# A change to a kernel

A Trainium2 kernel in raw Bass. Each change is traced through the code before it is run; then its result is given, and at the end why.

## The inputs

From the reference program:

~~~python
kernel_name = 'mk_adaln_d2_jaxref_r4_f7faf7'
~~~

The reference program's inputs, by name, type and shape:

~~~text
L0_attn_x: float32 [8, 512, 256]
L0_attn_Wqkv: float32 [768, 256]
L0_attn_Wproj: float32 [256, 256]
L0_attn_bproj: float32 [256]
L0_ffn_centroids: float32 [8, 256]
L0_ffn_ln_g: float32 [8, 256]
L0_ffn_ln_b: float32 [8, 256]
L0_ffn_w1: float32 [8, 1024, 256]
L0_ffn_b1: float32 [8, 1024]
L0_ffn_w2: float32 [8, 256, 1024]
L0_ffn_b2: float32 [8, 256]
L0_c: float32 [8, 256]
L0_wmod: float32 [256, 1536]
L1_attn_Wq: float32 [256, 256]
L1_attn_Wk: float32 [256, 256]
L1_attn_Wv: float32 [256, 256]
L1_attn_Wfc: float32 [256, 256]
L1_ffn_Wg: float32 [256, 8]
L1_ffn_W1: float32 [8, 256, 512]
L1_ffn_W2: float32 [8, 512, 256]
L1_c: float32 [8, 256]
L1_wmod: float32 [256, 1536]
~~~

## The kernel

This version passes the check below. Parts that the changes do not touch are left out, as marked.

~~~python
from contextlib import ExitStack
import numpy as np
import concourse.bass as bass
from concourse import mybir
ALU = mybir.AluOpType
ACT = mybir.ActivationFunctionType
AX = mybir.AxisListType
F32 = mybir.dt.float32
I32 = mybir.dt.int32
U32 = mybir.dt.uint32
P = 128
B, S, D = 8, 512, 256
# ... lines 13 to 15 left out
C = D // P
H, HD = 16, 16
E = 8
F0, F1 = 1024, 512
NTILE = NT + E - 1
CAP = T // E
DEEP = 6
# ... lines 23 to 29 left out
    before = -1.0 * (p[:, None] >= p[None, :])
# ... lines 31 to 41 left out
def two_layer_kernel(nc, a):
    ctx = ExitStack()
    with ctx:
# ... lines 45 to 53 left out
        vs = sbuf("vs", TB * C * 4 * 33)
# ... lines 55 to 61 left out
        mv = sbuf("mv", TB * 2)
        rstd = sbuf("rstd", TB)
        small = sbuf("small", 96)
        extra = sbuf("extra", 4 * P)
# ... lines 66 to 69 left out
        psall = ctx.enter_context(nc.psum_tensor("psall", [P, 8 * 512], F32))
# ... lines 71 to 75 left out
        vs4 = vs[:, :].rearrange("p (k q n) -> p k q n", k=TB, n=33)
        ident, before, ones, blocks = (cst[:, i * P:(i + 1) * P] for i in range(4))
# ... lines 78 to 88 left out
        class Carve:
            def __init__(self, region):
                self.region, self.at = region, 0
            def __call__(self, cols, dt=F32):
                ap = self.region[:, self.at:self.at + cols]
                self.at += cols
                assert self.at <= self.region.shape[1], self.at
# ... lines 96 to 191 left out
        kvm = [extra[:, c * PW:(c + 1) * PW] for c in range(C)]
        den_sb = extra[:, 3 * P:3 * P + TB * H]
# ... lines 194 to 196 left out
        stat_sets = [(st[:, :], mv[:, :], rstd[:, :])] + [
# ... lines 198 to 203 left out
        def hold_clock(eng, times, b_idle=ps[7][:, 0:P]):
# ... lines 205 to 215 left out
        def batch_steps(stages, last_stages=None):
            for s in range(B + AFTER_H):
                for lag, stage in last_stages if last_stages and s >= B + AFTER_O - 1 else stages:
                    if 0 <= s - lag < B:
                        stage(s - lag)
        def wait_some(eng, s, count, each=1):
# ... lines 222 to 226 left out
        def load_w2(eng, e, count=1):
# ... lines 228 to 277 left out
        def attn0_vector(eng):
# ... lines 279 to 281 left out
            ch.put(eng.memset(vs[:, :], 1.0))
# ... lines 283 to 291 left out
            def gather_moments(which):
# ... lines 293 to 296 left out
                last.then_inc(ev[f"mv{which}"], 1)
# ... lines 298 to 315 left out
            def phi_k(k):
                def stage(b):
                    eng.wait_ge(ev["ek"], b * TB + (k + 1))
                    eng.scalar_tensor_tensor(fk3[:, k, :], fk3[:, k, :], 1.0, ps[k % 2][:, 0:D], ALU.min, ALU.add).then_inc(ev["phik"], 1)
                return stage
# ... lines 321 to 351 left out
            def norm_h(b):
# ... lines 353 to 356 left out
                for half in range(2):
                    tiles = (2 * half, 2 * half + 1)
# ... lines 359 to 368 left out
            def norm_rows(b):
# ... lines 370 to 375 left out
            def add_half(b, half):
                eng.wait_ge(ev["pr"], b + 1 + half)
                eng.wait_ge(ev["pre"], 3 * b + 3)
                xh = x3[:, b * TB + 2 * half:b * TB + 2 * half + 2, :]
                eng.tensor_tensor(xh, ps[4 + half][:, :].rearrange("p (k d) -> p k d", d=D), xh, ALU.add).then_inc(ev["pa"], 1)
            def stats_half(b, half):
                st_, mv_, _ = stat_sets[1]
                eng.wait_ge(ev["pa"], b + 1 + half)
                for k in (2 * half, 2 * half + 1):
                    last = eng.bn_stats(st_[:, 6 * k:6 * k + 6], x3[:, b * TB + k, :])
                ch.do(last)
                for k in (2 * half, 2 * half + 1):
                    last = eng.bn_aggr(mv_[:, 2 * k:2 * k + 2], st_[:, 6 * k:6 * k + 6])
                last.then_inc(ev["mv2"], 1)
            def norm_half(b, half):
# ... lines 391 to 393 left out
                eng.wait_ge(ev["rs2"], b + 1 + half)
                eng.wait_ge(ev["oT"], b + 1)
                tiles = (2 * half, 2 * half + 1)
# ... lines 397 to 420 left out
            batch_steps([(AFTER_O, divide), (AFTER_H, norm_h), (AFTER_N, turn_mean_x), (AFTER_N, first_mods), (AFTER_QKV, phi_q), (AFTER_QKV, second_mods),
                         (AFTER_QKV, phi_k(0)), (AFTER_QKV, phi_k(1)), (AFTER_H, stats_h), (AFTER_O, add_attention), (AFTER_O, stats_sum),
                         (AFTER_QKV, phi_k(2)), (AFTER_O, gather_sum), (AFTER_QKV, phi_k(3)), (AFTER_H, norm_rows), (AFTER_QKV, mask_kv),
# ... lines 424 to 453 left out
        def attn0_scalar(eng):
# ... lines 455 to 458 left out
            def rstd_of(which, seen):
                _, mv_, rs_ = stat_sets[which - 1]
                def stage(b):
                    eng.wait_ge(ev[f"mv{which}"], seen(b))
                    var = mv_.rearrange("p (k s) -> p k s", s=2)[:, :, 1]
                    ch_ln.do(eng.activation(rs_, var, ACT.Ln, bias=eps_t[:, :]))
                    eng.activation(rs_, rs_, ACT.Exp, scale=-0.5).then_inc(ev[f"rs{which}"], 1)
                return stage
# ... lines 467 to 494 left out
            def keep_kv(k):
                def stage(b):
                    eng.wait_ge(ev["kv"], b * TB + (k + 1))
                    if k == 0:
                        wait_some(eng, ev["kvo"], b)
                        wait_some(eng, ev["oT"], b)
                    eng.activation(vs4[:, k, :, 0:32], ps[k % 2][:, D:2 * D].rearrange("p (q n) -> p q n", n=32), ACT.Copy)
                    eng.activation(fk3[:, k, :], ps[k % 2][:, 0:D], ACT.Exp)
                    eng.activation(ps[k % 2][:, 0:D], ps[k % 2][:, 0:D], ACT.Relu).then_inc(ev["ek"], 1)
                return stage
# ... lines 505 to 534 left out
            def rstd_half(b, half):
                _, mv_, rs_ = stat_sets[1]
                tiles = slice(2 * half, 2 * half + 2)
                eng.wait_ge(ev["mv2"], b + 1 + half)
                ch_ln.do(eng.activation(rs_[:, tiles], mv_.rearrange("p (k s) -> p k s", s=2)[:, tiles, 1], ACT.Ln, bias=eps_t[:, :]))
                eng.activation(rs_[:, tiles], rs_[:, tiles], ACT.Exp, scale=-0.5).then_inc(ev["rs2"], 1)
            def copy_half(b, half):
                eng.wait_ge(ev["hTT"], b + 1 + half)
                eng.wait_ge(ev["aff"], scored(b - 1))
                eng.activation(fq3[:, :, half * D:(half + 1) * D], ps[half][:, :].rearrange("p (c n) -> p c n", c=C), ACT.Copy).then_inc(ev["hTc"], 1)
# ... lines 545 to 570 left out
        def attn0_tensor(eng):
# ... lines 572 to 590 left out
            def kv_proj(tiles):
                def stage(b):
                    for k in tiles:
                        if k >= 2:
                            eng.wait_ge(ev["phik"], b * TB + (k - 1))
                        elif k == 0:
                            wait_some(eng, ev["key"], b - 2)
                        for c in range(C):
                            last = eng.matmul(ps[k % 2][:, :], h0T[:, c, k * P:(k + 1) * P], wqkv[:, c, D:3 * D], start=c == 0, stop=c == C - 1)
                        last.then_inc(ev["kv"], 1)
                return stage
# ... lines 602 to 619 left out
            def turn(src, at, b, ready, done, parts=1):
                for k in range(TB):
                    if k % (TB // parts) == 0:
                        eng.wait_ge(ev[ready], b * parts + (k * parts // TB + 1))
                    for c in range(C):
                        last = eng.transpose(ps[at + c][:, k * P:(k + 1) * P], src[:, k, c * P:(c + 1) * P], ident)
# ... lines 626 to 664 left out
            def project_half(b, half):
                eng.wait_ge(ev["oTc"], b + 1)
                eng.wait_ge(ev["pre"], 3 * b + 1)
                for k in (2 * half, 2 * half + 1):
# ... lines 669 to 672 left out
            def turn_half(b, half):
                eng.wait_ge(ev["key"], b)
                eng.wait_ge(ev["h"], 2 * b + 1 + half)
                for k in (2 * half, 2 * half + 1):
                    for c in range(C):
                        last = eng.transpose(ps[half][:, (2 * c + k % 2) * P:(2 * c + k % 2 + 1) * P], h_rows(b)[:, k, c * P:(c + 1) * P], ident)
                last.then_inc(ev["hTT"], 1)
            def score_half(b, half):
                eng.wait_ge(ev["hTc"], b + 1 + half)
                for k in (2 * half, 2 * half + 1):
                    for c in range(C):
                        last = eng.matmul(ps[0][:, k * E:(k + 1) * E], fq3[:, c, k * P:(k + 1) * P], cent[:, c, :], start=c == 0, stop=c == C - 1)
                if half:
# ... lines 686 to 706 left out
        cv = Carve(vs)
        onehot, eqx, rank = (cv(NT * E) for _ in range(3))
        cv = Carve(extra)
        incl, tmp = cv(NT * E), cv(NT * E)
        cmp = vs[:, NT * E:NT * E + (NTILE + 1) * E]
# ... lines 712 to 718 left out
        assert cr.at <= NT * D - NT * P
        cr.at = NT * D - NT * P
# ... lines 721 to 753 left out
            prefix_dve(eng, ch, p_pre, 2 * layer + 1)
            total = incl.rearrange("p (e t) -> p e t", e=E)[:, :, NT - 1]
            ch.do(eng.tensor_scalar(cnt_i, total, float(P - 1), None, ALU.add))
            ch.do(eng.tensor_scalar(cnt_i, cnt_i, 7, None, ALU.arith_shift_right))
            ch.do(eng.tensor_copy(tiles_f, cnt_i))
            ch.do(eng.tensor_tensor_scan(tiles_incl, ones[:, 0:E], tiles_f, 0.0, ALU.mult, ALU.add))
            ch.do(eng.tensor_tensor(tiles_f, tiles_incl, tiles_f, ALU.subtract))
            ch.do(eng.tensor_scalar(tiles_f, tiles_f, float(P), None, ALU.mult))
            ch.do(eng.tensor_tensor(te(rank), te(rank), bc_mid(tiles_f, NT), ALU.add))
            ch.do(eng.tensor_tensor(rank, rank, onehot, ALU.mult))
            ch.do(eng.tensor_reduce(amin, te(rank), AX.X, ALU.add))
        def invert_dve(eng, ch, layer):
            ch.do(eng.tensor_copy(slot_n, amin))
            ch.do(eng.tensor_scalar(low_i, slot_n, P - 1, None, ALU.bitwise_and))
            ch.do(eng.tensor_copy(low_f, low_i))
            ch.do(eng.tensor_tensor(base_f, amin, low_f, ALU.subtract))
            for n in range(0, NT, NT // LOW_PART):
                part = slice(n, n + NT // LOW_PART)
                if layer == 0 and n >= NT // 2:
                    eng.wait_ge(s_fin, 16 * (2 + 2 * (B - 2 + (2 if n > NT // 2 else 1))))
                ch.put(eng.tensor_tensor(tile_hot[:, part], bc_last(base_f[:, part], NTILE), bc_mid(tile_at, NT // LOW_PART), ALU.is_equal))
                eng.tensor_tensor(low_hot[:, part, :], bc_mid(count, NT // LOW_PART), bc_last(low_f[:, part], P), ALU.is_equal)
                ch.sync()
                pair = [P, NT // LOW_PART, NTILE, 2]
                eng.tensor_tensor(held[:, part], tile_hot[:, part].unsqueeze(3).broadcast_to(pair),
                                  tw3[:, part].unsqueeze(2).broadcast_to(pair), ALU.mult).then_inc(p_low, 1)
            ch.do(eng.tensor_tensor(te(cmp), bc_last(tile_no, E), bc_mid(tiles_incl, NTILE + 1), ALU.is_ge))
            ch.do(eng.tensor_reduce(texp_f, te(cmp), AX.X, ALU.add))
            ch.do(eng.tensor_scalar(tile_expert[:, :], texp_f, float(E - 1), None, ALU.min))
        def invert_pe(eng, layer):
            for t in range(NT):
                if t % (NT // LOW_PART) == 0:
                    eng.wait_ge(p_low, layer * LOW_PART + t * LOW_PART // NT + 1)
                last = eng.matmul(ps[2][:, 0:2 * NTILE], low_hot[:, t, :], held[:, t].rearrange("p n w -> p (n w)"), start=t == 0, stop=t == NT - 1)
            return last
        def keep_tokens(eng, ch):
            pairs = ps[2][:, 0:2 * NTILE].rearrange("p (n w) -> p n w", w=2)
            ch.put(eng.tensor_copy(slot_w[:, :], pairs[:, :, 1]))
            eng.tensor_scalar(tok_i[:, :], pairs[:, :, 0], float(T), None, ALU.add).then_inc(p_tok, 1)
            ch.sync()
        p_one, p_pre, p_exp, p_low, p_inv, p_tok = (sem("p_" + n) for n in "one pre exp low inv tok".split())
        cx = Carve(x)
        cx.at = DEEP * 3 * D
        wqkv1 = cx(C * 3 * D).rearrange("p (c n) -> p c n", c=C)
        b2bc = cx(E * D).rearrange("p (e d) -> p e d", e=E)
        cr = Carve(vs)
        cr.at = 3 * NT * E
        g0T = cr(C * E).rearrange("p (c e) -> p c e", c=C)
        be0T = cr(C * E).rearrange("p (c e) -> p c e", c=C)
        b1T = cr(F0 // P * E).rearrange("p (f e) -> p f e", e=E)
        def plan0_sync(eng):
            eng.wait_ge(ev["aff"], scored(B - 1))
            load_w2(eng, 3)
            load_w2(eng, 5, 3)
            eng.wait_ge(s_fin, 16 * (2 + 2 * B))
            eng.dma_start(g0T, a["ln_gT"]).then_inc(s_bias, 16)
            eng.dma_start(be0T, a["ln_bT"]).then_inc(s_bias, 16)
            eng.dma_start(b1T, a["b1T"]).then_inc(s_bias, 16)
            eng.dma_start(b2bc, a["b2"].unsqueeze(0).broadcast_to([P, E, D])).then_inc(s_bias, 16)
        def plan0_vector(eng):
            ch = dve["chain"]
            eng.wait_ge(ev["key"], B)
            choose(eng, ch).then_inc(p_one, 1)
            turn_mean(eng, B)
            ch.put(eng.tensor_copy(tw3[:, :, 0], token_less_all))
            eng.wait_ge(p_exp, 1)
            ch.do(eng.tensor_scalar(weight, weight, 1.0, None, ALU.add))
            ch.do(eng.reciprocal(weight, weight))
            place(eng, ch, 0)
            eng.wait_ge(s_fin, 16 * (2 + 2 * (B - 2)))
            invert_dve(eng, ch, 0)
            eng.wait_ge(p_inv, 1)
            keep_tokens(eng, ch)
        def plan0_tensor(eng):
            hold_clock(eng, 8)
            eng.wait_ge(p_one, 1)
            prefix_pe(eng, onehot, p_pre)
            hold_clock(eng, 30)
            invert_pe(eng, 0).then_inc(p_inv, 1)
        s_in = [sem(f"s_in{i}") for i in range(DEEP)]
# ... lines 834 to 843 stand in the diff
                    if not isinstance(i, int) or 0 <= at - lag < count:
                        stage(Tile(i, at - lag))
            for at in range(head):
                step(0, at)
            turns = (count - head) // DEEP
            with eng.Fori(0, turns) as i:
                for k in range(DEEP):
                    step(i, head + k)
            for at in range(head + DEEP * turns, count + max(lag for lag, _ in stages)):
                step(0, at)
# ... lines 854 to 859 stand in the diff
            hidT = [cv(nf * P) for _ in range(2)]
# ... lines 861 to 867 stand in the diff
            head = 7
            def expert_of(eng, t):
                return eng.value_load(tile_expert[0:1, bass.ds(t.j, 1)], min_val=0, max_val=E - 1)
            def on_sync(eng):
                eng.wait_ge(p_tok, layer + 1)
                eng.wait_ge(e_["tin"], 3)
                waits(eng, "sync")
                for par in range(2):
                    eng.wait_ge(s_st[par], 16 * ((NTILE + 1 - par) // 2))
            def on_gpsimd(eng):
                eng.wait_ge(p_tok, layer + 1)
                def fetch_rows(j):
                    wait_some(eng, e_["sum"], j - DEEP + 1)
                    eng.indirect_dma_start(xin[j % DEEP], None, src_d, bass.IndirectOffsetOnAxis(tok_i[:, j:j + 1].bitcast(U32), 0),
                                           bounds_check=T, oob_is_err=False).then_inc(s_in[j % DEEP], 16)
                def put_rows(j):
                    eng.wait_ge(e_["out" if normed else "sum"], j + 1)
                    eng.indirect_dma_start(dst_d, bass.IndirectOffsetOnAxis(tok_i[:, j:j + 1].bitcast(U32), 0), fout[j % 2], None,
                                           bounds_check=T - 1, oob_is_err=False).then_inc(s_st[j % 2], 16)
                for s in range(NTILE + DEEP):
                    if s < NTILE:
                        fetch_rows(s)
                    if s >= DEEP:
                        put_rows(s - DEEP)
            def on_tensor(eng):
                waits(eng, "tensor")
# ... lines 894 to 902 stand in the diff
                def up(t):
                    eng.wait_ge(e_["inT"], t.j + 1)
                    eng.wait_ge(e_["w"], t.j + (2 if t.after(1) else 1))
                    if t.after(2):
                        eng.wait_ge(e_["act"], t.j - 1)
                    for f in range(nf):
                        if t.static and t.j == 1 and f == nf // 2:
                            eng.wait_ge(e_["w"], 3)
                        for c in range(C):
                            last = eng.matmul(b_up[t.par][f // 4][:, (f % 4) * P:(f % 4 + 1) * P], w_now[:, c, f * P:(f + 1) * P],
                                              inT[t.par][:, c * P:(c + 1) * P], start=c == 0, stop=c == C - 1)
                        if t.static and t.j == 0 and f == nf // 2 - 1:
                            last.then_inc(e_["half"], 1)
                    last.then_inc(e_["up"], 1)
                def down(t):
                    e = expert_of(eng, t)
                    eng.wait_ge(e_["act"], t.j + 1)
                    if not t.after(1):
                        waits(eng, "down")
                    if t.after(2):
                        eng.wait_ge(e_["sum"], t.j - 1)
                    for f in range(nf):
                        last = eng.matmul(b_dn[t.par][:, 0:D], hidT[t.par][:, f * P:(f + 1) * P],
# ... lines 926 to 942 stand in the diff
                    if t.after(2):
                        eng.wait_ge(e_["dn"], t.j - 1)
                    settle(eng)
                    hidden_act(eng, e, hidT[t.par], b_up[t.par]).then_inc(e_["act"], 1)
                def rstd(t):
                    _, mv_, rs_ = ln[t.par]
                    eng.wait_ge(e_["mv"], t.j + 1)
# ... lines 950 to 958 stand in the diff
                        eng.wait_ge(e_["half"], 1)
                        settle(eng)
                        first = slice(0, nf * P // 2)
                        eng.tensor_copy(w_now[:, :, first], w_up[:, bass.ds(e, 1)].rearrange("p o c n -> p (o c) n")[:, :, first]).then_inc(e_["w"], 1)
                    if t.after(1):
                        eng.wait_ge(e_["up"], t.j)
                    settle(eng)
                    w_of_e = w_up[:, bass.ds(e, 1)].rearrange("p o c n -> p (o c) n")
                    part = slice(nf * P // 2 if t.static and t.j == 1 else 0, nf * P)
                    eng.tensor_copy(w_now[:, :, part], w_of_e[:, :, part]).then_inc(e_["w"], 1)
                def out_rows(t):
                    total = fout[t.par][:, wide - D:wide]
                    ffn = b_dn[t.par][:, 0:D]
                    if normed:
                        e = expert_of(eng, t)
                    eng.wait_ge(e_["dn"], t.j + 1)
                    eng.wait_ge(s_in[t.slot], (t.rounds + 1 + rounds_before[t.slot]) * 16)
                    if t.after(2):
                        eng.wait_ge(s_st[t.par], t.pairs * 16)
                    settle(eng)
                    if normed:
                        eng.tensor_tensor(total, ffn, bias_row(e), ALU.add).then_inc(e_["b"], 1)
                        eng.wait_ge(e_["b"], t.j + 1)
                        settle(eng)
                        ffn = total
                    eng.scalar_tensor_tensor(total, ffn, slot_w[:, bass.ds(t.j, 1)], xin[t.slot][:, 2 * D:], ALU.mult, ALU.mult).then_inc(e_["y"], 1)
                    eng.wait_ge(e_["y"], t.j + 1)
                    eng.tensor_tensor(total, total, xin[t.slot][:, D:2 * D], ALU.add).then_inc(e_["sum"], 1)
                    if normed:
                        st_, mv_, _ = ln[t.par]
                        eng.wait_ge(e_["sum"], t.j + 1)
                        settle(eng)
                        eng.bn_stats(st_, total).then_inc(e_["bs"], 1)
                        eng.wait_ge(e_["bs"], t.j + 1)
                        settle(eng)
                        eng.bn_aggr(mv_, st_).then_inc(e_["mv"], 1)
                def norm_rows(t):
# ... lines 996 to 1002 stand in the diff
            if who == "sync":
                eng.dma_start(wqkv1, a["wqkv1"]).then_inc(s_wa, 16)
                for k in range(TB):
                    eng.dma_start(wfc[k * 32:(k + 1) * 32].rearrange("r j n -> r (j n)"), a["wfc"]).then_inc(s_wa, 16)
                eng.dma_start(wg, a["wg"]).then_inc(s_wa, 16)
            elif who in ("vector", "scalar"):
                eng.wait_ge(s_bias, 64)
                if who == "vector":
                    eng.wait_ge(s_w1, 16)
            elif who == "down":
                eng.wait_ge(s_w2, 16 * W2_LOADS)
        def prep0(eng, e, dst, bank):
            for c in range(C):
                last = eng.activation(dst[:, c * P:(c + 1) * P], bank[:, c * P:(c + 1) * P], ACT.Identity,
                                      scale=g0T[:, c, bass.ds(e, 1)], bias=be0T[:, c, bass.ds(e, 1)])
            return last
        def relu0(eng, e, dst, banks):
            for f in range(F0 // P):
                last = eng.activation(dst[:, f * P:(f + 1) * P], banks[f // 4][:, (f % 4) * P:(f % 4 + 1) * P], ACT.Relu,
                                      bias=b1T[:, f, bass.ds(e, 1)])
            return last
        def bias0(e):
            return b2bc[:, bass.ds(e, 1), :].rearrange("p o d -> p (o d)")
        w_at = Carve(rows)
        w_at.at = 2 * D + C * F0 + 2 * F0 + 2 * 2 * D
        wfc = w_at(H // 2 * D).rearrange("p (j n) -> p j n", j=H // 2)
        wg = w_at(C * E).rearrange("p (c e) -> p c e", c=C)
        f0_sync, f0_gpsimd, f0_tensor, f0_scalar, f0_vector = expert_stage(0, "f0", cv, Carve(x), fin_d[0], nx_d, [0] * DEEP, wlo[:, :].rearrange("p (e c n) -> p e c n", e=E, c=C),
                     whi[:, :].rearrange("p (e f n) -> p e f n", e=E, n=D), F0 // P, prep0, relu0, bias0, waits0)
        GR = P // 8
        QD = 32
        HH = H // 2
        VW = 2 * HD
        cv = Carve(whi)
        zqk = [cv(P * H).rearrange("p (t h) -> p t h", h=H) for _ in range(2)]
        zk = [cv(P * H).rearrange("p (t h) -> p t h", h=H) for _ in range(2)]
        ebd = [cv(GR * P).rearrange("p (g n) -> p g n", g=GR) for _ in range(2)]
        sc = [cv(GR * 32).rearrange("p (g n) -> p g n", n=32) for _ in range(3)]
        oT = cv(HH * P).rearrange("p (j t) -> p j t", j=HH)
        h1 = [rows[:, i * D:(i + 1) * D] for i in range(2 + TB)]
        yb = cv(TB * D).rearrange("p (k d) -> p k d", d=D)
        cw = Carve(wlo)
        vp = [cw(HD + TB * GR * VW) for _ in range(3)]
        hT = [cw(C * S).rearrange("p (c n) -> p c n", c=C) for _ in range(2)]
        n1 = [cw(D) for _ in range(4)]
        vrow = [cw(D) for _ in range(2)]
        h1T = [cw(D) for _ in range(2 + TB)]
        mod3 = [cw(3 * D).rearrange("p (j d) -> p j d", d=D) for _ in range(2)]
        xr = [cw(TB * D).rearrange("p (k d) -> p k d", d=D) for _ in range(3)]
        mx1 = [cw(GR) for _ in range(2)]
        rs1 = [cw(GR) for _ in range(2)]
        ln2 = [(small[:, o:o + 6], small[:, o + 6:o + 8], small[:, o + 8:o + 9]) for o in range(0, 9 * (2 + TB), 9)]
        FIRST_LAST = NT - TB
        LAST = range(FIRST_LAST, NT)
        def one_of(two_and_last, t):
            return two_and_last[t % 2 if t < FIRST_LAST else 2 + t - FIRST_LAST]
        b_s = psall[:, 0:4 * 512].rearrange("p (g n) -> p g n", g=GR)
        b_y = [ps[k][:, 0:D] for k in range(TB)]
        b_qk = [ps[4], ps[5]]
        b_T = ps[6][:, 0:D]
        b_h = [bank[:, 0:D] for bank in (ps[6], ps[6], ps[4], ps[5], ps[1], ps[2])]
        b_lg = [bank[:, D:D + E] for bank in (ps[6], ps[6], ps[4], ps[5], ps[1], ps[2])]
        b_pv, b_v = ps[7][:, 0:D], ps[7][:, D:2 * D]
        v_d = nc.dram_tensor("v_turn", [NT, P, D], F32).ap()
        LAG_N, LAG_V, LAG_VST, LAG_QK, LAG_VLD, LAG_S = 2, 3, 4, 6, 7, 10
        LAG_MX, LAG_EX, LAG_ET, LAG_PV, LAG_Y = 11, 12, 13, 14, 15
        LAG_XLD, LAG_ROW, LAG_X, LAG_H = 14, 16, 19, 20
        def tile_steps(stages, project_steps=None):
            for s in range(NT + LAG_Y):
                for lag, stage in project_steps if project_steps and (s - LAG_Y) % TB == TB - 1 else stages:
                    if 0 <= s - lag < NT:
                        stage(s - lag)
        def done_by(t, lag, other, steps_ago=0):
            return min(max(t + lag - other - steps_ago + 1, 0), NT)
        names = "nT hT v ve qk qke ss comp msk mx sub ex sm mul et pv oT y ya xa mv2 rs2 h tH h1T lg key"
        c_ = {n: sem("c_" + n) for n in names.split()}
        s_n1 = [sem(f"s_n1{i}") for i in range(4)]
        s_hst = [sem(f"s_hst{i}") for i in range(2)]
        s_x1 = [sem(f"s_x1{i}") for i in range(2)]
        s_vst = [sem(f"s_vst{i}") for i in range(2)]
# ... lines 1083 to 1086 left out
        with nc.Block() as block:
# ... lines 1088 to 1165 left out
            def _(eng):
# ... lines 1167 to 1198 left out
                def stats_sum(t):
                    eng.wait_ge(c_["xa"], t + 1)
                    ln = one_of(ln2, t)
                    ch.do(eng.bn_stats(ln[0], xr[t // TB % 3][:, t % TB, :]))
                    eng.bn_aggr(ln[1], ln[0]).then_inc(c_["mv2"], 1)
                def norm2(t):
                    m3 = mod3[t // TB % 2]
                    h, (_, mean, rstd) = one_of(h1, t), one_of(ln2, t)
# ... lines 1207 to 1211 left out
                    eng.scalar_tensor_tensor(h, h, rstd, m3[:, 2, :], ALU.mult, ALU.add).then_inc(c_["h"], 1)
# ... lines 1213 to 1221 left out
            def _(eng):
# ... lines 1223 to 1226 left out
                def rstd2(t):
                    ln = one_of(ln2, t)
# ... lines 1229 to 1231 left out
                    eng.activation(ln[2], ln[1][:, 1:2], ACT.Ln, bias=eps_t[:, :]).then_inc(s_l, 1)
                    eng.wait_ge(s_l, t + 1)
                    eng.activation(ln[2], ln[2], ACT.Exp, scale=-0.5).then_inc(c_["rs2"], 1)
# ... lines 1235 to 1252 left out
                def compact(quads, done):
                    def stage(t):
                        eng.wait_ge(c_["ss"], t + 1)
                        wait_some(eng, c_["et"], t - 2)
                        for q in quads:
                            rows_q = slice(32 * q, 32 * q + 32)
                            last = eng.activation(sc[t % 3][rows_q], b_s[rows_q, :, 32 * q:32 * q + 32], ACT.Copy)
                        if done:
                            last.then_inc(c_["comp"], 1)
                    return stage
# ... lines 1263 to 1294 left out
            def _(eng):
# ... lines 1296 to 1326 left out
                def project(t):
                    if t % TB == TB - 1:
                        eng.wait_ge(c_["oT"], t + 1)
                        wait_some(eng, c_["comp"], done_by(t, LAG_Y, LAG_S, 1))
                        for j in range(HH):
                            for k in range(TB):
                                at = slice(k * QD, (k + 1) * QD)
                                last = eng.matmul(b_y[k], oT[at, j, :], wfc[at, j, :], start=j == 0, stop=j == HH - 1)
# ... lines 1335 to 1343 left out
                def weigh(t):
# ... lines 1345 to 1349 left out
                    for g in range(4):
                        for half in range(2):
                            for k in range(TB):
                                cell = (k * GR + 4 * p + g) * VW
                                v_at = slice(cell, cell + VW) if half else slice(cell + HD, cell + HD + VW)
                                e8 = ebd[t % 2][:, 4 * k + g, :].rearrange("p (t h) -> p t h", h=H)
                                last = eng.matmul(b_pv[k * QD:(k + 1) * QD, g * 8 * HH:(g + 1) * 8 * HH], vp[b % 3][:, v_at],
                                                  e8[:, :, half * HH:(half + 1) * HH], start=half == 0, stop=half == 1)
# ... lines 1358 to 1365 left out
                def scores(t):
# ... lines 1367 to 1371 left out
                    for g in range(4):
                        for k in range(TB):
                            at, tok = slice(k * QD, k * QD + HD), slice(32 * p + 8 * g, 32 * p + 8 * g + 8)
                            last = eng.matmul(b_s[:, 4 * k + g, :], zqk[b % 2][at, tok, :].rearrange("p t h -> p (t h)"),
                                              zk[b % 2][at, tok, :].rearrange("p t h -> p (t h)"), start=True, stop=True)
# ... lines 1377 to 1404 left out
        f1_sync, f1_gpsimd, f1_tensor, f1_scalar, f1_vector = expert_stage(1, "f1", Carve(rows), Carve(x), fin_d[1], a["out"],
                     [(NTILE - slot + DEEP - 1) // DEEP for slot in range(DEEP)], wlo[:, 0:8192].rearrange("p (e c n) -> p e c n", e=E, c=C),
# ... lines 1407 to 1522 left out
def kernel(L0_attn_x, L0_attn_Wqkv, L0_attn_Wproj, L0_attn_bproj, L0_ffn_centroids, L0_ffn_ln_g, L0_ffn_ln_b,
# ... lines 1524 to 1531 left out
    def turned(w):
        return np.swapaxes(np.asarray(w), -1, -2)
    def by_head(wq, wk):
        return np.concatenate([turned(w).reshape(D, H, HD) for w in (wq, wk)], 2).reshape(D, 2 * D)
    arrays = {
        "x": np.asarray(L0_attn_x).reshape(T, D),
        "wqkv0": k_major(turned(L0_attn_Wqkv)),
        "wproj0": k_major(turned(L0_attn_Wproj)),
        "bproj": np.asarray(L0_attn_bproj),
        "cent": k_major(turned(L0_ffn_centroids)),
        "ln_gT": k_major(turned(L0_ffn_ln_g)),
        "ln_bT": k_major(turned(L0_ffn_ln_b)),
        "w1": k_major(turned(L0_ffn_w1)).reshape(P, -1),
        "b1T": k_major(turned(L0_ffn_b1)),
        "w2": k_major(turned(L0_ffn_w2)).reshape(P, -1),
        "b2": np.asarray(L0_ffn_b2),
        "cT": np.stack([k_major(turned(L0_c)), k_major(turned(L1_c))], 1).reshape(P, -1),
        "wmod": np.stack([k_major(L0_wmod), k_major(L1_wmod)], 1),
        "wqkv1": np.concatenate([k_major(w) for w in (by_head(L1_attn_Wq, L1_attn_Wk), turned(L1_attn_Wv))], 2),
        "wfc": turned(L1_attn_Wfc).reshape(2, H // 2, HD, D).transpose(0, 2, 1, 3).reshape(2 * HD, -1),
# ... lines 1552 to 1566 left out
~~~

## The check

Each version is built for the chip and then run in the instruction-level simulator with its race detector on. The run must end, and the outputs must be finite and agree with the reference within bounds. A version can fail by a data race, a semaphore race, a deadlock, NaN or inf, wrong values, a read of memory that it has not written, or a refusal by the build. The simulator fills memory that was never written with NaN and refuses most reads of bytes that still belong to an earlier tile.

## Change 1, to the kernel above

~~~diff
--- before.py
+++ after.py
@@ -834,10 +834,12 @@
         class Tile:
             def __init__(self, i, at):
                 self.j, self.par, self.pairs = i * DEEP + at, at % 2, i * (DEEP // 2) + at // 2
-                self.slot, self.rounds = at % DEEP, i + at // DEEP
+                self.slot, self.rounds, self.odd_slot = at % DEEP, i + at // DEEP, at // 2 % 3
                 self.static = isinstance(i, int)
             def after(self, n):
                 return not self.static or self.j >= n
+            def by_blocks(self):
+                return self.par == 1 and self.after(3)
         def pipeline(eng, stages, head, count=NTILE):
             def step(i, at):
                 for lag, stage in stages:
@@ -854,6 +856,8 @@
         def expert_stage(layer, tag, cv, cx, src_d, dst_d, rounds_before, w_up, w_down, nf, prep_in, hidden_act, bias_row, waits):
             normed = bias_row is not None
             wide = 2 * D if normed else D
+            turned = [vs[:, i * D:(i + 1) * D] for i in range(2)] + [extra[:, 0:D]]
+            ahead = 2 if normed else 0
             xin = [cx(3 * D) for _ in range(DEEP)]
             inT = [cv(D) for _ in range(2)]
             w_now = cv(C * nf * P).rearrange("p (c n) -> p c n", c=C)
@@ -861,7 +865,7 @@
             fout = [cv(wide) for _ in range(2)]
             ln = [(small[:, o:o + 6], small[:, o + 6:o + 8], small[:, o + 8:o + 9]) for o in (0, 9)]
             nbank = nf * P // 512
-            names = "tin inT w half up act dn y sum" + (" b bs mv ln rs out" if normed else "")
+            names = "tin inT w half up act dn y sum" + (" tb b bs mv ln rs out" if normed else "")
             e_ = {n: sem(f"{tag}_{n}") for n in names.split()}
             s_st = [sem(f"{tag}_st{i}") for i in range(2)]
             b_in, b_up, b_dn = ps[0], [ps[1:1 + nbank], ps[3:3 + nbank]], ps[5:7]
@@ -894,9 +898,11 @@
                 hold_clock(eng, 25)
                 eng.wait_ge(p_tok, layer + 1)
                 def turn_in(t):
+                    if normed and t.by_blocks():
+                        return
                     eng.wait_ge(s_in[t.slot], (t.rounds + 1 + rounds_before[t.slot]) * 16)
                     if t.after(1):
-                        eng.wait_ge(e_["inT"], t.j)
+                        eng.wait_ge(e_["inT"], t.j - 1 if normed and t.after(2) else t.j)
                     for c in range(C):
                         last = eng.transpose(b_in[:, c * P:(c + 1) * P], xin[t.slot][:, c * P:(c + 1) * P], ident)
                     last.then_inc(e_["tin"], 1)
@@ -926,17 +932,23 @@
                                           w_down[:, bass.ds(e, 1), f, :].rearrange("p o n -> p (o n)"),
                                           start=f == 0, stop=f == nf - 1)
                     last.then_inc(e_["dn"], 1)
-                pipeline(eng, [(0, turn_in), (1, up), (2, down)], head)
+                pipeline(eng, [(ahead, turn_in), (ahead + 1, up), (ahead + 2, down)], head)
             def on_scalar(eng):
                 eng.wait_ge(p_tok, layer + 1)
                 waits(eng, "scalar")
                 def act_in(t):
                     e = expert_of(eng, t)
-                    eng.wait_ge(e_["tin"], t.j + 1)
+                    blocks_in = normed and t.by_blocks()
+                    if blocks_in:
+                        eng.wait_ge(e_["tb"], t.pairs)
+                    elif normed and t.after(2):
+                        eng.wait_ge(e_["tin"], t.pairs + 2)
+                    else:
+                        eng.wait_ge(e_["tin"], t.j + 1)
                     if t.after(2):
                         eng.wait_ge(e_["up"], t.j - 1)
                     settle(eng)
-                    prep_in(eng, e, inT[t.par], b_in).then_inc(e_["inT"], 1)
+                    prep_in(eng, e, inT[t.par], turned[t.odd_slot] if blocks_in else b_in).then_inc(e_["inT"], 1)
                 def act_hidden(t):
                     e = expert_of(eng, t)
                     eng.wait_ge(e_["up"], t.j + 1)
@@ -950,9 +962,25 @@
                     eng.activation(rs_, mv_[:, 1:2], ACT.Ln, bias=eps_t[:, :]).then_inc(e_["ln"], 1)
                     eng.wait_ge(e_["ln"], t.j + 1)
                     eng.activation(rs_, rs_, ACT.Exp, scale=-0.5).then_inc(e_["rs"], 1)
-                pipeline(eng, ([(3, rstd)] if normed else []) + [(0, act_in), (1, act_hidden)], head)
+                pipeline(eng, ([(ahead + 3, rstd)] if normed else []) + [(ahead, act_in), (ahead + 1, act_hidden)], head)
             def on_vector(eng):
                 waits(eng, "vector")
+                def turn_blocks(half):
+                    def stage(t):
+                        if not t.by_blocks():
+                            return
+                        if half == 0:
+                            eng.wait_ge(s_in[t.slot], (t.rounds + 1 + rounds_before[t.slot]) * 16)
+                            if t.after(7):
+                                eng.wait_ge(e_["inT"], t.j - 5)
+                        to = turned[t.odd_slot].rearrange("p (c i t) -> p c i t", c=C, i=4)
+                        rows_in = xin[t.slot][:, 0:D].rearrange("p (c q d) -> p c q d", c=C, q=4)
+                        for i in (2 * half, 2 * half + 1):
+                            for q in range(4):
+                                last = eng.transpose(to[32 * q:32 * q + 32, :, i, :], rows_in[32 * i:32 * i + 32, :, q, :])
+                        if half:
+                            last.then_inc(e_["tb"], 1)
+                    return stage
                 def fetch_weights(t):
                     e = expert_of(eng, t)
                     if t.static and t.j == 1:
@@ -996,7 +1024,10 @@
                     _, mv_, rs_ = ln[t.par]
                     eng.wait_ge(e_["rs"], t.j + 1)
                     eng.tensor_scalar(fout[t.par][:, 0:D], fout[t.par][:, D:2 * D], mv_[:, 0:1], rs_, ALU.subtract, ALU.mult).then_inc(e_["out"], 1)
-                pipeline(eng, [(0, fetch_weights)] + ([(3, norm_rows)] if normed else []) + [(2, out_rows)], head)
+                if normed:
+                    pipeline(eng, [(ahead, fetch_weights), (0, turn_blocks(0)), (1, turn_blocks(1)), (ahead + 3, norm_rows), (ahead + 2, out_rows)], head)
+                else:
+                    pipeline(eng, [(0, fetch_weights), (2, out_rows)], head)
             return on_sync, on_gpsimd, on_tensor, on_scalar, on_vector
         cv = Carve(rows)
         def waits0(eng, who):
~~~

### Trace

1. The hunks in order.
- Tile: adds `odd_slot = at // 2 % 3` and `by_blocks()` (odd tiles from 3 on).
- expert_stage: adds `turned`, three 256-column buffers over vs[0:256], vs[256:512] and extra[0:256], and `ahead` (2 for layer 0, 0 for layer 1).
- names: adds semaphore `tb`, normed only.
- turn_in: skips block tiles, and changes its `inT` wait that guards b_in = ps[0].
- on_tensor pipeline: lags become 2, 3, 4.
- act_in: waits on `tb` or on a new `tin` count, and reads `turned` or ps[0]. Scalar lags move by `ahead`.
- on_vector: adds turn_blocks, 32x32 transposes from xin to turned, incrementing `tb`. The normed vector pipeline is re-lagged.

2. Sizes. NT = 32, NTILE = 39, DEEP = 6, head = 7, turns = 32 // 6 = 5. The Fori covers steps 7 to 36. Layer 0's largest lag is 5, so the tail runs steps 37 to 43 and reaches tile 38. Step 7 passes Tile(i, at) with at from 2 (lag 5) to 7 (lag 0). `after(n)` is true in the loop. Dynamic turn_in and act_in start at tile 5, so all special cases below that stay static. Down starts at tile 3, so `waits(eng, "down")` still happens in the static head. The re-lagging closes.

3. Do the new indices follow j? j // 2 = 3i + at // 2, so `odd_slot` is (j // 2) % 3: tiles 3, 5, 7, 9 get slots 1, 2, 0, 1. Tile 9 reuses tile 3's buffer and waits `inT >= 4`, which is act_in(3) done. Tile 7 waits inT >= 2 for a first use. Reuse is closed by `eng.wait_ge(e_["inT"], t.j - 5)`.

4. `tb` count: tile 3 is the first increment, and `t.pairs` = 1; tile 5 gives 2; tile 37 gives 18. It matches.

5. `tin` count: turn_in runs for 0, 1, 2, 4, 6, giving counts 1, 2, 3, 4, 5. act_in(2) waits pairs + 2 = 3, act_in(4) waits 4, act_in(6) waits 5. Tiles 0 and 1 wait 1 and 2. It matches. on_sync's `wait_ge(e_["tin"], 3)` is reachable through tile 2.

6. Is the single bank ps[0] still guarded between its users? Writers are turn_in(0), (1), (2), (4), (6). The reader is act_in on scalar, which raises inT by one per tile.
- turn_in(1): `after(1)`, not `after(2)`, waits inT >= 1. act_in(0) has read the bank.
- turn_in(2): `after(2)` is true, so it waits inT >= 2 - 1 = 1. The previous contents are tile 1's, whose reader act_in(1) raises inT to 2.
- turn_in(4): waits inT >= 3; the previous user is tile 2, whose reader gives 3. Right.
- turn_in(6): waits 5, previous user tile 4 gives 5. Right.
Only tile 2 is one short: the skip of odd tiles begins at 3, but the weaker wait begins at 2.

7. Does another wait on the tensor queue cover tile 2? Step 3 issues turn_in(1), up(0). Step 4 issues turn_in(2), then up(1), down(0). up(0) waits `e_["inT"], 1` and `e_["w"], 1`. w = 1 comes from vector's fetch_weights(0), which has no wait on scalar's act_in. s_in[2] comes from gpsimd's fetch_rows(2), whose `sum` wait count is -3, so it carries nothing. up(1), which waits inT >= 2, comes after turn_in(2).

8. Does the scalar side give an order? act_in(1) waits tin >= 2 and has no `up` wait. It issues before act_hidden(0). No tensor instruction before turn_in(2) waits on anything act_in(1) or later raises: down(0), which waits `act`, is issued after. So turn_in(2)'s transposes into ps[0][:, 0:256] and prep0's activation reads of `bank[:, c * P:(c + 1) * P]` for tile 1 are unordered. On values, up(0)'s 16 matmuls give act_in(1) some time, so the numbers may come out right, but nothing enforces it. The Trainium skill's PSUM page says a TensorE write and a ScalarE read of one bank and quadrant at once raise PSUM_COLLISION, and that PSUM must be guarded by semaphore per bank.

9. Remaining: do `turned` buffers hit live data? vs[0:256] is onehot, vs[256:512] is eqx and part of cmp (256..576), extra[0:256] is incl. The biases g0T, be0T, b1T sit at vs 768..864 and are untouched. The printed readers of the planning data are vector, earlier in its chain, and prefix_pe, which p_pre orders before place's later steps. No fault here.

10. Is the block transpose right? `to[32q+d, c, i, t]` receives `rows_in[32i+t, c, q, d]`, which is column c*128 + 32i + t of partition 32q + d: the same layout as the PE transposes. Each is SBUF to SBUF in 32x32 blocks, one input, which VectorE has.

11. xin reuse: fetch_rows(j) waits sum >= j - 5, which out_rows(j-6) raises, later on the vector queue than both halves of turn_blocks(j-6) and, through `dn`, after PE's turn_in.

12. Deadlock? At step s vector waits s_in for tile s. Its fetch needs sum >= s - 5, and out_rows(s-6) ran in vector step s - 2. The preceding put_rows(s-7) needs out = s - 6, from norm_rows(s-7) in vector step s - 2. inT >= s - 5 needs act_in(s-6). All are earlier.

13. Weighing: indices, counts, buffers and layout hold. The one fault is turn_in(2) waiting inT >= 1 where tile 1's read needs 2. No path orders the ps[0] write against act_in(1), on any schedule, and a race detector should report it early in layer 0's expert stage. The forecast is a data race on PSUM bank 0.

Verdict before the run: it fails with a data race (chance of passing: 7 in 100).

### Result

The version failed with a data race.

~~~text
PsumBankConflict: PSUM bank conflict (core 0): PE WRITE(psall) and the earlier Activation READ(psall) both use PSUM bank 0, partitions 0-31, and nothing orders them: the earlier instruction is Activation instruction #277 and engine PE is only synchronized with Activation instructions through #275.
Prior Instruction I-4289 : ACT Activation out=[dt.float32@rows_set+384:[[8192, 128], [1, 128]]] in=[dt.float32@psall_set+128:[[4096, 128], [1, 128]], dt.float32@vs_set:R[Activation_tmp_4281][[1056, 128], [1, 1]], dt.float32@vs_set:R[Activation_tmp_4287][[1056, 128], [1, 1]], 0] func=ActivationFunctionType.Identity  update:S[f0_inT]++1
Current Instruction I-8045 :  PE Matmult wait:S[f0_inT]>=1 out=[dt.float32@psall_set:[[4096, 128], [1, 128]]] in=[dt.float32@cst_set:[[1135, 128], [1, 128]], dt.float32@x_set+1536:[[8192, 128], [1, 128]]] start_tensor_calc=True stop_tensor_calc=True is_transpose=True tile_size=(128, 128) tile_position=(0, 0) 
~~~

## Trying a fix

Steps 6 to 8 found it. The read at `psall_set+128` filling `rows_set+384` is `act_in(1)`'s second half, Activation #277. The PE write reads `x_set+1536`, `xin[2]`: `turn_in(2)`. Its `f0_inT>=1` covers only through #275; tile 2 needs 2, so the weaker wait must begin at tile 3.

~~~diff
--- before.py
+++ after.py
@@ -903,5 +903,5 @@
                     eng.wait_ge(s_in[t.slot], (t.rounds + 1 + rounds_before[t.slot]) * 16)
                     if t.after(1):
-                        eng.wait_ge(e_["inT"], t.j - 1 if normed and t.after(2) else t.j)
+                        eng.wait_ge(e_["inT"], t.j - 1 if normed and t.after(3) else t.j)
                     for c in range(C):
                         last = eng.transpose(b_in[:, c * P:(c + 1) * P], xin[t.slot][:, c * P:(c + 1) * P], ident)
~~~

Tile 2 now waits for `inT` at 2, which `act_in(1)` raises. Tiles 4 and 6 keep 3 and 5, and loop tiles keep `t.j - 1`. `act_in(1)` needs only `tin` at 2, raised by `turn_in(1)`, so no cycle arises. The buffers and `tb` counts recount cleanly. What remains is a second fault that this early one hid, perhaps in the planning regions that `turned` overlays or in left-out lines, so passing is likely but not certain. Chance of passing: 88 in 100.

The patched version passed the check.

The pass confirms that this early race is gone and that no second fault was hidden behind it in the check; the patched version was not run on a chip. The patch cures the fault: it adds only the order that tile 2 lacked. It gives up no part of the change and no safe overlap, since tiles 4, 6 and those of the loop keep their counts.

## Why change 1 failed

The rule that decides the case is the skill's PSUM page: an engine's read and a TensorE write of one bank and quadrant must be ordered by a semaphore. Before the change every tile used ps[0], and a wait for `t.j` always covered the previous tile's reader.

A chip would be exposed too: tile 1's columns could be overwritten before they are read, besides the collision that step 8 names.

The trace in hindsight. The forecast was right, and for the real cause. Step 6 decided it by setting tile 2's wait against the count it needed; steps 7 and 8 showed that no other wait closes the gap.

Step 9 rests partly on left-out lines for the regions carved from vs. The patched version keeps the `turned` buffers, the `tb` counts and the new lags, so those doubts are settled in the simulator only.

To carry over. When some tiles stop using a shared PSUM bank and a wait count is lowered for it, list the tiles that still use the bank and check at the first skipped tile and its neighbours that each writer waits for the previous user's reader. The lower count may start only at a writer whose preceding tile no longer uses the bank. Here that is tile 4, and `after(3)` gives the same result as `after(4)` because tile 3 is skipped.
